# Scores of batch 1 moved into batch 0's attention phase on the ff banks, with earlier projections, stack loads and first score unit

A Trainium2 kernel in raw Bass, reviewed for correctness before it was run.

## The reference

~~~python
import numpy as np
import jax
import jax.numpy as jnp
def _softmax(x, axis=-1):
    return jax.nn.softmax(x, axis=axis)
def _gelu(x):
    return jax.nn.gelu(x, approximate=True)
def _silu(x):
    return jax.nn.silu(x)
def _sigmoid(x):
    return jax.nn.sigmoid(x)
def _layernorm(x, axis=-1, eps=1e-05):
    m = jnp.mean(x, axis=axis, keepdims=True)
    v = jnp.var(x, axis=axis, keepdims=True)
    return (x - m) / jnp.sqrt(v + eps)
def _scatter_add(tgt, idx, src, axis=0):
    return tgt.at[idx].add(src)
def _segment_sum(src, seg, n):
    return jax.ops.segment_sum(src, seg, n)
kernel_name = 'mk_seq_postln_d1_jaxref_r8_8ce2a7'
def setup_inputs(seed: int=0):
    np.random.seed(seed)
    _w = jnp.asarray
    def _L0_attn_setup():
        import jax, jax.numpy as jnp
        import numpy as np
        H = 16
        def _split_heads(x, h):
            B, T, D = x.shape
            return x.reshape(B, T, h, D // h).transpose(0, 2, 1, 3)
        key = jax.random.key(seed)
        ks = jax.random.split(key, 7)
        B, T, D = (2, 256, 256)
        s = 0.02
        return {'x': jax.random.normal(ks[0], (B, T, D), dtype=jnp.float32), 'Wq1': jax.random.normal(ks[1], (D, D), dtype=jnp.float32) * s, 'Wq2': jax.random.normal(ks[2], (D, D), dtype=jnp.float32) * s, 'Wk': jax.random.normal(ks[3], (D, D), dtype=jnp.float32) * s, 'Wv': jax.random.normal(ks[4], (D, D), dtype=jnp.float32) * s, 'Wlam': jax.random.normal(ks[5], (D, H), dtype=jnp.float32) * s, 'Wo': jax.random.normal(ks[6], (D, D), dtype=jnp.float32) * s}
    _L0_attn_in = _L0_attn_setup()
    def _L0_ffn_setup():
        import jax, jax.numpy as jnp
        import numpy as np
        HIDDEN = 256
        INTER = 1024
        MOE_INTER = 128
        N_ROUTED = 8
        NUM_LOCAL = 8
        TOP_K = 2
        B, S = (4, 256)
        def _mlp(x, gw, uw, dw):
            g = x @ gw.T
            u = x @ uw.T
            return g * jax.nn.sigmoid(g) * u @ dw.T
        key = jax.random.key(seed)
        ks = jax.random.split(key, 8)
        std = 0.02
        return {'hidden_states': jax.random.normal(ks[0], (B, S, HIDDEN), jnp.float32), 'router_weight': jax.random.normal(ks[1], (N_ROUTED, HIDDEN), jnp.float32) * std, 'sh_gate': jax.random.normal(ks[2], (INTER, HIDDEN), jnp.float32) * std, 'sh_up': jax.random.normal(ks[3], (INTER, HIDDEN), jnp.float32) * std, 'sh_down': jax.random.normal(ks[4], (HIDDEN, INTER), jnp.float32) * std, 'r_gate': jax.random.normal(ks[5], (MOE_INTER, HIDDEN), jnp.float32) * std, 'r_up': jax.random.normal(ks[6], (MOE_INTER, HIDDEN), jnp.float32) * std, 'r_down': jax.random.normal(ks[7], (HIDDEN, MOE_INTER), jnp.float32) * std}
    _L0_ffn_in = _L0_ffn_setup()
    _d = {'L0_attn_x': _L0_attn_in['x'], 'L0_attn_Wq1': _L0_attn_in['Wq1'], 'L0_attn_Wq2': _L0_attn_in['Wq2'], 'L0_attn_Wk': _L0_attn_in['Wk'], 'L0_attn_Wv': _L0_attn_in['Wv'], 'L0_attn_Wlam': _L0_attn_in['Wlam'], 'L0_attn_Wo': _L0_attn_in['Wo'], 'L0_ffn_router_weight': _L0_ffn_in['router_weight'], 'L0_ffn_sh_gate': _L0_ffn_in['sh_gate'], 'L0_ffn_sh_up': _L0_ffn_in['sh_up'], 'L0_ffn_sh_down': _L0_ffn_in['sh_down'], 'L0_ffn_r_gate': _L0_ffn_in['r_gate'], 'L0_ffn_r_up': _L0_ffn_in['r_up'], 'L0_ffn_r_down': _L0_ffn_in['r_down']}
    _x0 = _d['L0_attn_x']
    _d['L0_attn_x'] = jax.random.normal(jax.random.fold_in(jax.random.key(seed), 1), (8, 256, 256), dtype=_x0.dtype)
    del _x0
    return _d
def reference(L0_attn_x, L0_attn_Wq1, L0_attn_Wq2, L0_attn_Wk, L0_attn_Wv, L0_attn_Wlam, L0_attn_Wo, L0_ffn_router_weight, L0_ffn_sh_gate, L0_ffn_sh_up, L0_ffn_sh_down, L0_ffn_r_gate, L0_ffn_r_up, L0_ffn_r_down):
    def _L0_attn_ref(x, Wq1, Wq2, Wk, Wv, Wlam, Wo):
        import jax, jax.numpy as jnp
        import numpy as np
        H = 16
        def _split_heads(x, h):
            B, T, D = x.shape
            return x.reshape(B, T, h, D // h).transpose(0, 2, 1, 3)
        B, T, D = x.shape
        d = D // H
        q1 = _split_heads(x @ Wq1, H)
        q2 = _split_heads(x @ Wq2, H)
        k = _split_heads(x @ Wk, H)
        v = _split_heads(x @ Wv, H)
        q = jnp.concatenate([q1, q2], axis=1)
        k2 = jnp.repeat(k, 2, axis=1)
        v2 = jnp.repeat(v, 2, axis=1)
        scale = 1.0 / jnp.sqrt(jnp.asarray(d, dtype=x.dtype))
        scores = jnp.einsum('bhqd,bhkd->bhqk', q, k2) * scale
        causal = jnp.tril(jnp.ones((T, T), dtype=bool))
        scores = jnp.where(causal, scores, jnp.finfo(scores.dtype).min)
        p = jax.nn.softmax(scores, axis=-1)
        y = jnp.einsum('bhqk,bhkd->bhqd', p, v2)
        y1, y2 = (y[:, :H], y[:, H:])
        lam = jax.nn.sigmoid(x @ Wlam).transpose(0, 2, 1)[..., None]
        y = y1 - lam * y2
        y = y.transpose(0, 2, 1, 3).reshape(B, T, D)
        return y @ Wo
    def _L0_ffn_ref(hidden_states, router_weight, sh_gate, sh_up, sh_down, r_gate, r_up, r_down):
        import jax, jax.numpy as jnp
        import numpy as np
        HIDDEN = 256
        INTER = 1024
        MOE_INTER = 128
        N_ROUTED = 8
        NUM_LOCAL = 8
        TOP_K = 2
        B, S = (4, 256)
        def _mlp(x, gw, uw, dw):
            g = x @ gw.T
            u = x @ uw.T
            return g * jax.nn.sigmoid(g) * u @ dw.T
        Bsz, Seq, H = hidden_states.shape
        x = hidden_states.reshape(-1, H)
        logits = x.astype(jnp.float32) @ router_weight.astype(jnp.float32).T
        topk_vals, topk_idx = jax.lax.top_k(logits, TOP_K)
        topk_w = jax.nn.softmax(topk_vals, axis=-1)
        slot_mask = (topk_idx < NUM_LOCAL).astype(topk_w.dtype)
        comb_w = jnp.sum(topk_w * slot_mask, axis=-1).astype(x.dtype)
        shared = _mlp(x, sh_gate, sh_up, sh_down)
        routed = _mlp(x, r_gate, r_up, r_down) * comb_w[:, None]
        return (shared + routed).reshape(Bsz, Seq, H)
    x = L0_attn_x
    x = _layernorm(x + _L0_attn_ref(x, L0_attn_Wq1, L0_attn_Wq2, L0_attn_Wk, L0_attn_Wv, L0_attn_Wlam, L0_attn_Wo), axis=-1)
    x = _layernorm(x + _L0_ffn_ref(x, L0_ffn_router_weight, L0_ffn_sh_gate, L0_ffn_sh_up, L0_ffn_sh_down, L0_ffn_r_gate, L0_ffn_r_up, L0_ffn_r_down), axis=-1)
    return x
_drawn_inputs = setup_inputs
def setup_inputs(seed=0):
    import zlib
    import numpy as np
    out = dict(_drawn_inputs(seed))
    spreads = {}
    factors = {'L0_attn_Wq1': 8.0,
     'L0_attn_Wq2': 8.0,
     'L0_attn_Wk': 8.0,
     'L0_attn_Wv': 3.24,
     'L0_attn_Wlam': 8.0,
     'L0_attn_Wo': 3.257,
     'L0_ffn_router_weight': 64.0,
     'L0_ffn_r_gate': 4.858,
     'L0_ffn_r_up': 4.773,
     'L0_ffn_r_down': 4.764,
     'L0_ffn_sh_gate': 3.593,
     'L0_ffn_sh_up': 3.556,
     'L0_ffn_sh_down': 3.549}
    for name, (base, spread) in spreads.items():
        noise = np.random.default_rng([zlib.crc32(name.encode()), seed]).standard_normal(out[name].shape)
        drawn = base * np.exp(spread * noise) if base else spread * noise
        out[name] = jnp.asarray(drawn.astype(out[name].dtype))
    for name, factor in factors.items():
        out[name] = (out[name] * factor).astype(out[name].dtype)
    return out
~~~

## The kernel before

This version passed the check below.

Parts that the change does not touch are left out, as marked.

~~~python
from contextlib import ExitStack
import concourse.bass as bass
from concourse import mybir
P = 128
B, T, D = 8, 256, 256
HEADS = 16
HEAD_DIM = D // HEADS
QHEADS = 2 * HEADS
INTER, MOE_INTER, ROUTED = 1024, 128, 8
TT = T // P
DK = D // P
FF_UNITS = (INTER + MOE_INTER) // P
SHARED_UNITS = INTER // P
QK_BLOCKS = 3 * D // P
Q_BLOCKS = 2 * D // P
QK_JOBS = QK_BLOCKS // 2
Q_JOBS = Q_BLOCKS // 2
BLOCK_HEADS = P // HEAD_DIM
PROJ_COLS = 4 * D + HEADS
Q_PARTS = (0, 0, 0, 1, 1, 2)
K_PARTS = (0, 1, 2, 0, 1, 0)
SLOTS = len(Q_PARTS)
STACK_LOADS = 2 * SLOTS
STACK_ROWS = SLOTS * HEAD_DIM
MAX_PARTS = 2
GROUPS = 8
CONSTS = 6
ROUTER_STEPS = 5
LN_STEPS = 2 * TT
NORM1_STEPS = LN_STEPS
SCALE_STEPS = 4
SCALE_GROUP, SCALE_UNIT = 3, 2
LAST_STEPS = 3
V_COLS = 32
RING = 3
STACKS = 2
X_SLOTS = 3
REST_SLOTS = 2
HALF = P // 2
Q_TILES = T // HALF
KEY_BLOCKS = D // P
S_TILE_HEADS = (8, 4, 2, 2)
S_JOBS = tuple((i, j) for i, heads in enumerate(S_TILE_HEADS) for j in range(HEADS // heads))
S_UNITS = len(S_JOBS)
T_UNITS = 3 * GROUPS
DOWN_CHUNKS = 4
QK_AT = (3, 6, 10)
X1T_AT, ROUTER_AT, LOGIT_AT = 11, 15, 19
SHARED_AT, ROUTED_AT = (1, 5, 8, 12), 18
FF_FIRST, FF_MAX, FF_Y0, FF_Y1 = 0, range(1, 4), 7, 8
FF_SCORES = {1: 4, 3: 5, 5: 6}
PROJ_CHUNKS = QK_JOBS + 1
W_PROJ = PROJ_CHUNKS
W_OUT = W_PROJ + 1
W_ROUTER = W_OUT + 1
SCALE = float(HEAD_DIM) ** -0.5
NEG = -3.0e38
EPS = 1e-5
F32 = mybir.dt.float32
F32R = mybir.dt.float32r
BF16 = mybir.dt.bfloat16
ALU = mybir.AluOpType
ACT = mybir.ActivationFunctionType
AX_X = mybir.AxisListType.X
def build_layer(nc, x, xT, w_proj, w_out, w_gu, w_down, w_router, out):
    with ExitStack() as ctx:
        def sb(name, shape, dt=F32):
            return ctx.enter_context(nc.sbuf_tensor(name, shape, dt))
        def sem(name):
            return ctx.enter_context(nc.semaphore(name))
        scratch = nc.dram_tensor("qk_parts_dram", [3, HEAD_DIM, BLOCK_HEADS, QK_JOBS, 2 * T], BF16, kind="Internal").ap()
# ... lines 72 to 116 left out
        GU_PIECES = ((1, slice(0, gu_cols), prob_flat[:, DK * PROJ_COLS:DK * PROJ_COLS + gu_cols]),
                     (0, slice(0, yv_cols), yv[:, :, :].rearrange("p g t -> p (g t)")),
                     (0, slice(yv_cols, gu_cols), mlp_out[:, RING, 0:gu_cols - yv_cols]))
        DOWN_PIECES = ((slice(0, RING), mlp_out[:, 0:RING, :]), (slice(RING, 2 * RING), gate_t[:, :, :]),
                       (slice(2 * RING, FF_UNITS), h_full[:, :, :]))
        W_GATE_UP = len(GU_PIECES)
        W_DOWN = W_GATE_UP + len(DOWN_PIECES)
        def proj_chunk(c):
            return slice(c * 2 * P, (c + 1) * 2 * P if c < QK_JOBS else PROJ_COLS)
        ring = [ctx.enter_context(nc.psum_tensor(f"ring{k}", [P, 512], F32)) for k in range(RING)]
        ybank = [ctx.enter_context(nc.psum_tensor(f"ybank{k}", [P, 512], F32)) for k in range(2)]
        misc = ctx.enter_context(nc.psum_tensor("misc", [P, 512], F32))
        ff = [ctx.enter_context(nc.psum_tensor(f"ff{k}", [P, 512], F32)) for k in range(2)]
# ... lines 130 to 158 left out
        ATTN_STEPS = 1 + 3 * TT + NORM1_STEPS
        def is_first(b):
            return b == 0
        def rest_slot(b, n):
# ... lines 163 to 174 left out
        def qk_bank(b, n):
            return (ybank[0], ybank[1], misc if is_first(b) else ybank[0])[n]
        def load_part(queue, b, p):
            queue.wait_ge(parts_stored[p], (b + 1) * (16 * QK_JOBS))
            for s in range(SLOTS):
                rows = slice(s, STACK_ROWS, SLOTS)
                if Q_PARTS[s] == p:
                    queue.dma_start(q_stacks[b % STACKS][rows, :, :, :], scratch[p, :, :, 0:Q_JOBS, :]).then_inc(stack_loaded, 16)
                if K_PARTS[s] == p:
                    queue.dma_start(k_stacks[b % STACKS][rows, :, :, :].rearrange("p r h t -> p r (h t)"), scratch[p, :, :, Q_JOBS, :]).then_inc(stack_loaded, 16)
        block = ctx.enter_context(nc.Block())
        @block.sync
        def _(sp):
            def load_xt(b):
                if not is_first(b):
                    sp.wait_ge(xt_hi_done, b)
                    sp.wait_ge(xt_lo_done, b)
                sp.dma_start(xt_raw[:, :, :], xT[b].rearrange("(k p) t -> p k t", p=P)).then_inc(xt_loaded, 16)
            def store_part(b, n, p):
                sp.wait_ge((qk_h_done, qk_m_done, qk_l_done)[p], b * QK_JOBS + n + 1)
# ... lines 195 to 199 left out
            def load_stacks(b, parts):
                if b >= STACKS:
                    sp.wait_ge(t_full, (b - STACKS + 1) * T_UNITS)
                for p in parts:
                    load_part(sp, b, p)
            def load_max(b):
                for p, made in enumerate((max_h_done, max_l_done)):
                    sp.wait_ge(made, b + 1)
                    sp.dma_start(q_stacks[b % STACKS][STACK_ROWS + p:STACK_ROWS + p + 1, :, :, :], max_parts[:, p, :]).then_inc(max_loaded, 16)
            def load_x(b):
                if b >= X_SLOTS:
                    sp.wait_ge(out_stored, (b - X_SLOTS + 1) * 16)
                elif b > 0:
                    sp.wait_ge(w_lo_done, W_ROUTER)
                sp.dma_start(xz[b % X_SLOTS][:, :, :], x[b].rearrange("(t p) d -> p t d", p=P)).then_inc(x_loaded, 16)
            def store_out(b):
                sp.wait_ge(out_done, (b + 1) * TT)
                sp.dma_start(out[b].rearrange("(t p) d -> p t d", p=P), xz[b % X_SLOTS][:, :, :]).then_inc(out_stored, 16)
            def iteration(i, has_next=True, has_last=True):
                load_x(i)
                if has_next:
                    store_parts(i + 1, range(QK_JOBS))
                if i + 2 < B:
                    load_xt(i + 2)
                load_max(i)
                if has_next:
                    load_stacks(i + 1, range(3))
                if is_first(i):
                    for n, (units, raw) in enumerate(DOWN_PIECES):
                        sp.dma_start(raw, w_down.rearrange("(n p) d -> p n d", p=P)[:, units, :]).then_inc(wd_loaded[n], 16)
                if has_last:
                    store_out(i - 2)
            load_xt(0)
            for c in range(PROJ_CHUNKS):
                cols = proj_chunk(c)
                sp.dma_start(wp_raw[:, :, cols], w_proj[:, cols].rearrange("(k p) n -> p k n", p=P)).then_inc(wp_loaded[c], 16)
            sp.dma_start(wo_raw, w_out.rearrange("(k p) n -> p k n", p=P)).then_inc(wo_loaded, 16)
            sp.wait_ge(consts_made, 1)
            sp.dma_start(wr_raw[:, :, 0:ROUTED], w_router.rearrange("(k p) n -> p k n", p=P)).then_inc(wr_loaded, 16)
            for n, (k, cols, raw) in enumerate(GU_PIECES):
                sp.dma_start(raw, w_gu[k * P:(k + 1) * P, cols]).then_inc(wg_loaded[n], 16)
            for n, p in ((0, 0), (1, 0), (0, 1), (2, 0), (1, 1), (2, 1), (0, 2), (1, 2), (2, 2)):
                store_part(0, n, p)
            load_stacks(0, range(1, 3))
            load_xt(1)
            for i in range(B):
                iteration(i, has_next=i + 1 < B, has_last=i >= 2)
            store_out(B - 2)
            for t in range(TT):
                sp.wait_ge(out_done, (B - 1) * TT + t + 1)
                sp.dma_start(out[B - 1, t * P:(t + 1) * P, :], xz[(B - 1) % X_SLOTS][:, t, :]).then_inc(out_stored, 16)
            sp.wait_ge(out_stored, 16 * (B - 1 + TT))
        @block.gpsimd
        def _(pool):
# ... lines 254 to 273 left out
            pool.memset(v_ones[:, :, :, HEAD_DIM:HEAD_DIM + 1], 1.0).then_inc(consts_made, 1)
            def split_xt(b):
                pool.wait_ge(xt_hi_done, b + 1)
                pool.tensor_tensor(xt_lo[:, :, :], xt_raw[:, :, :], xt_hi[:, :, :].bitcast(F32), ALU.subtract).then_inc(xt_lo_done, 1)
# ... lines 278 to 313 left out
            def causal(b, groups):
                for g in groups:
                    first = prob[:, g % RING, 0:2, 0:T].rearrange("p x (i c) -> p x i c", i=2)
                    last = prob[:, g % RING, 2, :].rearrange("p (x i c) -> p x i c", x=2, i=2)
                    for units, v in ((2, first), (3, last)):
                        pool.wait_ge(exp_done, b * T_UNITS + 3 * g + units)
                        pool.affine_select(out=v, in_=v, compare_op=ALU.is_ge, fill=0.0, base=0,
                                           pattern=[[0, 2], [HALF, 2], [0, 2], [1, HALF]], channel_multiplier=-1).then_inc(causal_done, 1)
# ... lines 322 to 325 left out
            def add_routed(b):
# ... lines 327 to 329 left out
                pool.tensor_tensor(z[:, :, :], z[:, :, :], routed_out, ALU.add).then_inc(z2_done, TT)
            def iteration(i, has_next, has_prev, has_last):
                if has_next:
                    split_xt(i + 1)
# ... lines 334 to 376 left out
        def _(act):
            def copy(o, i):
                return nc.scalar.activation(o, i, ACT.Copy)
            def split_xt(b):
                act.wait_ge(xt_loaded, (b + 1) * 16)
                copy(xt_hi[:, :, :], xt_raw[:, :, :]).then_inc(xt_hi_done, 1)
# ... lines 383 to 396 left out
            def values(b, t):
                act.wait_ge(v_full, b * TT + t + 1)
                copy(v_ones[:, t, :, 0:HEAD_DIM], ring[1 + t][:, 0:D].rearrange("p (h d) -> p h d", h=HEADS)).then_inc(v_copied, 1)
                act.activation(lam_th[:, t, :], ring[1 + t][:, D:D + HEADS], ACT.Tanh, scale=0.5).then_inc(v_done, 1)
            def max_first(b):
                act.wait_ge(maxT_full, b + 1)
                if not is_first(b):
                    act.wait_ge(max_loaded, b * (16 * MAX_PARTS))
                copy(max_parts[:, 0, :], misc[0:HEADS * Q_TILES, 0:P]).then_inc(max_h_done, 1)
            def exps(b, g, units=range(3)):
                for u in units:
                    act.wait_ge(t_full, b * T_UNITS + 3 * g + u + 1)
                    if u == 0 and g >= RING:
                        act.wait_ge(pv_full, b * GROUPS + g - RING + 1)
                    act.activation(prob[:, g % RING, u, :], ring[u][:, :], ACT.Exp, scale=SCALE).then_inc(exp_done, 1)
            def gate_tanh(b, n):
                act.wait_ge(gu_full, b * FF_UNITS + n + 1)
                if is_first(b) and n == 0:
                    act.wait_ge(mlp_w_lo_done, W_DOWN)
                if n >= RING:
                    act.wait_ge(h_done, b * FF_UNITS + n - RING + 1)
                act.activation(gate_t[:, n % RING, :], ff[n % 2][:, 0:T], ACT.Tanh, scale=0.5).then_inc(gate_th_done, 1)
            def h_first(b, n):
                act.wait_ge(h_done, b * FF_UNITS + n + 1)
                copy(h_hi[:, n, :], h_full[:, n % RING, :]).then_inc(h_hi_done, 1)
            def mlp_units(b, units):
                for n in units:
# ... lines 424 to 435 left out
            def x1T_first(b):
                act.wait_ge(x1T_full, b + 1)
                copy(x1T_hi[:, :, :], misc[:, :].rearrange("p (k t) -> p k t", k=DK)).then_inc(x1T_hi_done, 1)
            def router(b, bank=ff[0]):
                act.wait_ge(logitT_full, b + 1)
                copy(logitT[:, :], bank[0:ROUTED, 0:T]).then_inc(logitT_done, 1)
            def router_exp(b):
                act.wait_ge(router_step, b * ROUTER_STEPS + 1)
                act.activation(comb[:, 1, :], comb[:, 0, :], ACT.Exp).then_inc(top_exp_done, 1)
            def copy_shared(b):
                act.wait_ge(shared_full, b + 1)
                if not is_first(b):
                    act.wait_ge(z2_shared_done, b)
                copy(shared_out, ff[1][:, :].rearrange("p (t d) -> p t d", t=TT)).then_inc(shared_copied, 1)
            def scale_routed(b):
                act.wait_ge(routed_full, b + 1)
                act.wait_ge(router_step, (b + 1) * ROUTER_STEPS)
                if not is_first(b):
                    act.wait_ge(z2_done, b * TT)
                for t in range(TT):
                    act.activation(routed_out[:, t, :], ff[0][:, t * D:(t + 1) * D], ACT.Copy,
                                   scale=comb[:, 5, t:t + 1]).then_inc(routed_copied, 1)
            def iteration(i, has_next, has_prev, has_last):
                if has_next:
                    split_xt(i + 1)
                    raw_part(i + 1, 0)
                    first_part(i + 1, 0)
                    second_part(i + 1, 0)
                    raw_part(i + 1, 1)
                    first_part(i + 1, 1)
                if has_prev:
                    first_norm(i - 1)
                if has_next:
                    second_part(i + 1, 1)
                    raw_part(i + 1, 2)
# ... lines 471 to 475 left out
                if has_last:
                    copy_shared(i - 2)
                if has_prev:
                    router(i - 1)
                if has_last:
                    scale_routed(i - 2)
                if has_prev:
                    router_exp(i - 1)
                    mlp_units(i - 1, (FF_FIRST,))
                max_first(i)
                if has_prev:
                    mlp_units(i - 1, FF_MAX)
                if is_first(i):
                    act.wait_ge(mlp_w_lo_done, 1)
                exps(i, 0)
                if has_prev:
                    h_first(i - 1, FF_MAX[-1])
                for g in range(1, GROUPS):
                    exps(i, g)
                    if has_prev and g in FF_SCORES:
# ... lines 496 to 520 left out
            split_weight(wp_hi[:, :, proj_chunk(QK_JOBS)], wp_raw[:, :, proj_chunk(QK_JOBS)], wp_loaded[QK_JOBS])
            second_part(0, 0)
            first_part(0, QK_JOBS - 1)
            for n in range(1, QK_JOBS):
                second_part(0, n)
            act.wait_ge(consts_made, CONSTS)
            for t in range(TT):
                values(0, t)
            load_part(act, 0, 0)
            split_weight(wo_hi[:, :, :], wo_raw, wo_loaded)
            split_weight(wr_hi[:, :, :], wr_raw, wr_loaded)
            for n, (k, cols, raw) in enumerate(GU_PIECES):
                split_weight(wg_hi[:, k, cols], raw, wg_loaded[n], mlp_w_hi_done)
            for i in range(B):
                iteration(i, i + 1 < B, i >= 1, i >= 2)
            first_norm(B - 1)
            x1T_first(B - 1)
            router(B - 1, ybank[1])
            mlp_units(B - 1, range(1))
# ... lines 540 to 543 left out
        def _(pe):
            def product(o, lhs_hi, lhs_lo, rhs_hi, rhs_lo, first, last):
                pe.matmul(o, lhs_lo, rhs_hi, start=first, stop=False)
                pe.matmul(o, lhs_hi, rhs_lo, start=False, stop=False)
                return pe.matmul(o, lhs_hi, rhs_hi, start=False, stop=last)
            def qk_job(b, n):
                if n == 0:
                    pe.wait_ge(xt_hi_done, b + 1)
# ... lines 552 to 576 left out
                                 k == 0, k == DK - 1)
                mm.then_inc(v_full, 1)
            def keys_of(b, rows, n, tokens):
                block, row = divmod(n, BLOCK_HEADS)
                return k_stacks[b % STACKS][rows, row, block, tokens]
            def q_pair(b, rows, n, columns):
                block, row = divmod(n, BLOCK_HEADS)
                return q_stacks[b % STACKS][rows, row, block, columns]
            def s_unit(b, u):
                if u == 0:
                    if not is_first(b):
                        pe.wait_ge(exp_done, b * T_UNITS - RING + 1)
                elif u < RING:
                    pe.wait_ge(v_done, b * TT + u)
                else:
                    pe.wait_ge(max_done, b * S_UNITS + u - RING + 1)
                bank = ring[u % RING]
                i, columns, keys = s_job(u)
                o = bank[:, 0:len(columns) * keys].rearrange("p (h k) -> p h k", k=keys)
                pe.matmul(o[:, :, keys - HALF:keys], ident_b[:, :], mask_b[:, :].unsqueeze(1).to_broadcast([P, len(columns), HALF]),
                          start=True, stop=False, skip_group_check=True)
                rows = slice(0, STACK_ROWS)
                for j, c in enumerate(columns):
                    row, block = spot(c)
                    mm = pe.matmul(o[:, j, :], q_stacks[b % STACKS][rows, row, block, i * P:(i + 1) * P], k_stacks[b % STACKS][rows, row, block, 0:keys],
                                   start=False, stop=True, skip_group_check=True)
                mm.then_inc(s_full, 1)
            def max_job(b, has_prev):
                pe.wait_ge(max_done, b * S_UNITS + S_UNITS)
                if has_prev:
                    pe.wait_ge(x1T_lo_done, b)
                mm = pe.transpose(misc[0:HEADS * Q_TILES, 0:P], neg_max[:, :, :].rearrange("p c i -> p (c i)"), ident[:, :])
                mm.then_inc(maxT_full, 1)
            def t_group(b, g):
                rows = slice(0, STACK_ROWS + MAX_PARTS)
                for u in range(3):
                    if g == 0:
                        pe.wait_ge(max_done, b * S_UNITS + S_UNITS - RING + u + 1)
                    else:
                        pe.wait_ge(exp_done, b * T_UNITS + 3 * (g - 1) + u + 1)
                    if u < 2:
                        n = 2 * g + u
                        mm = pe.matmul(ring[u][:, :], keys_of(b, rows, n, slice(0, P)), q_pair(b, rows, n, slice(0, 2 * T)), start=True, stop=True)
                    else:
                        for j in range(2):
                            n = 2 * g + j
                            mm = pe.matmul(ring[u][:, j * T:(j + 1) * T], keys_of(b, rows, n, slice(P, T)), q_pair(b, rows, n, slice(T, 2 * T)),
                                           start=True, stop=True)
                    mm.then_inc(t_full, 1)
            def pv_group(b, g, has_next):
                bank = ybank[g % 2]
                if g >= 2:
                    pe.wait_ge(yv_done, b * GROUPS + g - 1)
                elif has_next:
                    n = (QK_JOBS - 1, 1)[g]
# ... lines 632 to 637 left out
                for t in range(TT):
                    pe.wait_ge(causal_done, b * (2 * GROUPS) + 2 * g + t + 1)
                    for j in range(4):
                        if t == 0:
# ... lines 642 to 647 left out
            def y_jobs(b, t):
                for k, (done, full) in enumerate(((y1_done, y1_full), (y2_done, y2_full))):
                    if t == 0:
                        pe.wait_ge(yv_done, b * GROUPS + (k + 1) * (GROUPS // 2))
                        pe.wait_ge(yv_done, b * GROUPS + GROUPS - 1 + k)
                    else:
                        pe.wait_ge(done, b * TT + t)
# ... lines 655 to 657 left out
            def yT_job(b):
                pe.wait_ge(max_l_done, b + 1)
                for t in range(TT):
                    pe.wait_ge(y_done, b * TT + t + 1)
# ... lines 662 to 670 left out
                    pe.wait_ge(w_lo_done, W_OUT)
                for t in range(TT):
                    q = slice(t * P, (t + 1) * P)
                    for k in range(DK):
                        mm = product(ybank[0][:, t * D:(t + 1) * D], yT_hi[:, k, q], yT_lo[:, k, q], wo_hi[:, k, :], wo_lo[:, k, :],
                                     k == 0, k == DK - 1)
                mm.then_inc(wo_full, 1)
            def x1T_job(b):
                pe.wait_ge(yT_lo_done, b + 1)
                for t in range(TT):
                    pe.wait_ge(x1_done, b * TT + t + 1)
                    for k in range(DK):
                        mm = pe.transpose(misc[:, k * T + t * P:k * T + (t + 1) * P], xz[b % X_SLOTS][:, t, k * P:(k + 1) * P], ident[:, :])
                mm.then_inc(x1T_full, 1)
            def gu_units(b, units, router_first=True):
                for n in units:
                    if n == 0:
                        pe.wait_ge(x1T_hi_done, b + 1)
                        pe.wait_ge(x1T_lo_done, b + 1)
# ... lines 690 to 707 left out
                    mm.then_inc(gu_full, 1)
            def router_job(b, bank=ff[0]):
                pe.wait_ge(x1T_hi_done, b + 1)
                pe.wait_ge(x1T_lo_done, b + 1)
# ... lines 712 to 718 left out
                mm.then_inc(logitT_full, 1)
            def logit_job(b, bank=ff[1]):
                if not is_first(b) and bank is ff[1]:
                    pe.wait_ge(shared_copied, b)
# ... lines 723 to 725 left out
                mm.then_inc(logit_full, 1)
            def down(bank, t, units, first, last):
                for n in units:
                    q = slice(t * P, (t + 1) * P)
                    mm = product(bank[:, t * D:(t + 1) * D], h_hi[:, n, q], h_lo[:, n, q], wd_hi[:, n, :], wd_lo[:, n, :],
                                 n == first, n == last)
                return mm
            def shared_chunk(b, c, bank=ff[1]):
                half = SHARED_UNITS * TT // DOWN_CHUNKS
                t, n = divmod(c * half, SHARED_UNITS)
# ... lines 736 to 738 left out
                if c == DOWN_CHUNKS - 1:
                    mm.then_inc(shared_full, 1)
            def routed_job(b, bank=ff[0]):
                if bank is ff[0]:
                    pe.wait_ge(logitT_done, b + 2)
                pe.wait_ge(h_lo_done, (b + 1) * FF_UNITS)
                for t in range(TT):
                    mm = down(bank, t, range(SHARED_UNITS, FF_UNITS), SHARED_UNITS, FF_UNITS - 1)
                mm.then_inc(routed_full, 1)
            def iteration(i, has_next, has_prev, has_last):
                if i == 2:
                    pe.wait_ge(mlp_w_lo_done, W_DOWN)
                pe.wait_ge(stack_loaded, (i + 1) * (16 * STACK_LOADS))
                for u in range(S_UNITS):
                    s_unit(i, u)
                    if has_next and u in QK_AT:
                        qk_job(i + 1, QK_AT.index(u))
                    if has_last and u in SHARED_AT:
                        shared_chunk(i - 2, SHARED_AT.index(u))
                    if has_prev and u == X1T_AT:
                        x1T_job(i - 1)
                    if has_prev and u == ROUTER_AT:
                        router_job(i - 1)
                    if has_last and u == ROUTED_AT:
                        routed_job(i - 2)
                    if has_prev and u == LOGIT_AT:
                        logit_job(i - 1)
                if has_prev:
                    gu_units(i - 1, (FF_FIRST,))
                max_job(i, has_prev)
                if has_prev:
                    gu_units(i - 1, FF_MAX)
                pe.wait_ge(max_loaded, (i + 1) * (16 * MAX_PARTS))
                for g in range(GROUPS + 2):
                    if g < GROUPS:
                        t_group(i, g)
                    if g in FF_SCORES and has_prev:
                        gu_units(i - 1, (FF_SCORES[g],))
                    if g >= 2:
                        pv_group(i, g - 2, has_next)
                y_jobs(i, 0)
                if has_prev:
                    gu_units(i - 1, (FF_Y0,))
                y_jobs(i, 1)
                if has_prev:
                    gu_units(i - 1, (FF_Y1,))
                if has_next:
                    v_job(i + 1, 0)
                yT_job(i)
                if has_next:
                    v_job(i + 1, 1)
                wo_job(i)
            for n in range(QK_JOBS):
                qk_job(0, n)
            pe.wait_ge(w_hi_done, W_PROJ)
            pe.wait_ge(w_lo_done, W_PROJ)
            for t in range(TT):
                v_job(0, t)
            pe.wait_ge(consts_made, CONSTS)
            for i in range(B):
                iteration(i, i + 1 < B, i >= 1, i >= 2)
            for c in range(DOWN_CHUNKS - 1):
# ... lines 801 to 816 left out
        def _(dve):
            def stepper(semaphore, done):
                count = [done]
                def step(ins):
                    count[0] = count[0] + 1
                    ins.then_inc(semaphore, 1)
                def settle():
                    dve.wait_ge(semaphore, count[0])
                return step, settle
            def norm_stats(which, z, step, settle):
                for t in range(TT):
                    step(dve.bn_stats(ln_stats[:, which, t, :], z[:, t, :]))
            def norm_mean(which, step, settle):
                settle()
                for t in range(TT):
                    step(dve.bn_aggr(ln_mv[:, which, t, :], ln_stats[:, which, t, :]))
            def split_xt(b):
                dve.wait_ge(xt_hi_done, b + 1)
                dve.tensor_tensor(xt_lo[:, :, :], xt_raw[:, :, :], xt_hi[:, :, :].bitcast(F32), ALU.subtract).then_inc(xt_lo_done, 1)
            def qk_rest(b, n):
                dve.wait_ge(qk_h_done, b * QK_JOBS + n + 1)
                if n >= REST_SLOTS:
                    dve.wait_ge(qk_l_done, n + 1 - REST_SLOTS)
                dve.tensor_tensor(psum_order(rest_slot(b, n)), psum_order(qk_bank(b, n)[:, :]), part_order(0, n), ALU.subtract).then_inc(qk_rest_done, 1)
            def row_max(b, u):
                dve.wait_ge(s_full, b * S_UNITS + u + 1)
                i, columns, keys = s_job(u)
                dve.tensor_reduce(neg_max[:, columns.start:columns.stop, i], ring[u % RING][:, 0:len(columns) * keys].rearrange("p (h k) -> p h k", k=keys),
                                  AX_X, ALU.max,
                                  negate=True).then_inc(max_done, 1)
            def max_second(b):
                dve.wait_ge(max_h_done, b + 1)
                dve.tensor_tensor(max_parts[:, 1, :], misc[0:HEADS * Q_TILES, 0:P], max_parts[:, 0, :], ALU.subtract).then_inc(max_l_done, 1)
            def mlp_unit(b, n):
                dve.wait_ge(gate_th_done, b * FF_UNITS + n + 1)
                dve.scalar_tensor_tensor(gate_t[:, n % RING, :], gate_t[:, n % RING, :], 1.0, ff[n % 2][:, 0:T], ALU.add,
                                         ALU.mult).then_inc(gate_done, 1)
                dve.wait_ge(gate_done, b * FF_UNITS + n + 1)
                if n >= RING:
                    dve.wait_ge(h_lo_done, b * FF_UNITS + n - RING + 1)
                dve.scalar_tensor_tensor(h_full[:, n % RING, :], gate_t[:, n % RING, :], 0.5, ff[n % 2][:, T:2 * T], ALU.mult,
                                         ALU.mult).then_inc(h_done, 1)
            def evacuate_pv(b, g):
                dve.wait_ge(pv_full, b * GROUPS + g + 1)
                dve.tensor_copy(yv[:, g, :], ybank[g % 2][:, 0:T]).then_inc(yv_done, 1)
            def normalize_y(b, t, step, settle):
                def heads(bank):
                    return bank[:, :].rearrange("p (h c) -> p h c", c=V_COLS)
                def wide(r):
# ... lines 866 to 886 left out
            def add_input(b):
# ... lines 888 to 891 left out
                dve.wait_ge(z1_done, b + 1)
            def x1T_second(b):
                dve.wait_ge(x1T_hi_done, b + 1)
                dve.tensor_tensor(x1T_lo[:, :, :], misc[:, :].rearrange("p (k t) -> p k t", k=DK), x1T_hi[:, :, :].bitcast(F32),
                                  ALU.subtract).then_inc(x1T_lo_done, 1)
            def router_top(b, step, bank=ff[1]):
                dve.wait_ge(logit_full, b + 1)
                for t in range(TT):
                    dve.max(top8[:, t, :], bank[:, t * ROUTED:(t + 1) * ROUTED]).then_inc(top_done, 1)
                dve.wait_ge(top_done, (b + 1) * TT)
                step(dve.tensor_tensor(comb[:, 0, :], top8[:, :, 1], top8[:, :, 0], ALU.subtract))
            def router_sum(b, step, settle):
                dve.wait_ge(top_exp_done, b + 1)
                step(dve.tensor_scalar(comb[:, 2, :], comb[:, 1, :], 1.0, None, ALU.add))
# ... lines 906 to 910 left out
                step(dve.tensor_tensor(comb[:, 5, :], comb[:, 3, :], comb[:, 4, :], ALU.add))
            def add_shared(b, bank=ff[1]):
                z = xz[b % X_SLOTS]
                dve.wait_ge(shared_full, b + 1)
                dve.tensor_tensor(z[:, :, :], bank[:, :].rearrange("p (t d) -> p t d", t=TT), z[:, :, :], ALU.add).then_inc(z2_shared_done, 1)
            def add_routed(b, bank=ff[0]):
                z = xz[b % X_SLOTS]
                dve.wait_ge(routed_full, b + 1)
                dve.wait_ge(z2_shared_done, b + 1)
                dve.wait_ge(router_step, (b + 1) * ROUTER_STEPS)
                for t in range(TT):
                    dve.scalar_tensor_tensor(z[:, t, :], bank[:, t * D:(t + 1) * D], comb[:, 5, t:t + 1], z[:, t, :], ALU.mult,
                                             ALU.add).then_inc(z2_done, 1)
            def second_norm_start(b, step, settle):
                dve.wait_ge(z2_done, (b + 1) * TT)
                norm_stats(1, xz[b % X_SLOTS], step, settle)
                norm_mean(1, step, settle)
            def second_norm_end(b):
                dve.wait_ge(norm2_scale, 2 * (b + 1))
                z = xz[b % X_SLOTS]
                for t in range(TT):
                    dve.tensor_scalar(z[:, t, :], z[:, t, :], ln_mv[:, 1, t, 0:1], ln_t[:, 1, 1, t:t + 1], ALU.subtract,
                                      ALU.mult).then_inc(out_done, 1)
            def last_tile(t, step, settle):
                z = xz[(B - 1) % X_SLOTS][:, t, :]
                one = slice(t, t + 1)
# ... lines 937 to 945 left out
                step(dve.bn_aggr(ln_mv[:, 1, t, :], ln_stats[:, 1, t, :]))
                dve.wait_ge(last_scale, 2 * (t + 1))
                dve.tensor_scalar(z, z, ln_mv[:, 1, t, 0:1], ln_t[:, 1, 1, one], ALU.subtract, ALU.mult).then_inc(out_done, 1)
            def iteration(i, has_prev, has_last):
                attn = stepper(attn_step, i * ATTN_STEPS)
                router_steps = stepper(router_step, (i - 1) * ROUTER_STEPS)
                norm2 = stepper(norm2_step, (i - 2) * LN_STEPS)
                if has_prev:
                    before = stepper(attn_step, i * ATTN_STEPS - NORM1_STEPS + TT)
                for u in range(S_UNITS):
                    row_max(i, u)
                    if has_prev:
                        if u == 0:
                            norm_mean(0, *before)
                        if u - 2 == X1T_AT:
                            x1T_second(i - 1)
                        if u - 1 == LOGIT_AT:
                            router_top(i - 1, router_steps[0])
                if has_prev:
                    mlp_unit(i - 1, FF_FIRST)
                max_second(i)
                attn[0](dve.tensor_scalar(lam[:, :, :], lam_th[:, :, :], 0.5, 0.5, ALU.mult, ALU.add))
                if has_prev:
                    for n in FF_MAX:
                        mlp_unit(i - 1, n)
                        if n == FF_MAX[0]:
                            router_sum(i - 1, *router_steps)
                for g in range(GROUPS):
                    if g == 0 and is_first(i):
                        dve.wait_ge(mlp_w_lo_done, W_GATE_UP)
                    if has_prev and g + 1 in FF_SCORES:
                        mlp_unit(i - 1, FF_SCORES[g + 1])
                    evacuate_pv(i, g)
                    if has_last:
                        if g == 0:
                            second_norm_start(i - 2, *norm2)
                        elif g == SCALE_GROUP + 2:
                            second_norm_end(i - 2)
                normalize_y(i, 0, *attn)
                if has_prev:
                    mlp_unit(i - 1, FF_Y0)
                normalize_y(i, 1, *attn)
                if has_prev:
                    mlp_unit(i - 1, FF_Y1)
                yT_second(i)
                add_input(i)
                norm_stats(0, xz[i % X_SLOTS], *attn)
            def split_weight(n, lo, raw, hi):
                dve.wait_ge(w_hi_done, n)
                dve.tensor_tensor(lo, raw, hi.bitcast(F32), ALU.subtract).then_inc(w_lo_done, 1)
            def split_mlp_weight(n, lo, raw, hi):
                dve.wait_ge(mlp_w_hi_done, n)
                dve.tensor_tensor(lo, raw, hi.bitcast(F32), ALU.subtract).then_inc(mlp_w_lo_done, 1)
            split_xt(0)
            for c in range(QK_JOBS):
                split_weight(c + 1, wp_lo[:, :, proj_chunk(c)], wp_raw[:, :, proj_chunk(c)], wp_hi[:, :, proj_chunk(c)])
# ... lines 1002 to 1030 left out
_OUT = ((B, T, D), "float32")
def kernel(**inputs):
# ... lines 1033 to 1051 left out
    args = {n: nc.dram_tensor(n, v.shape, mybir.dt.from_np(v.dtype), kind="ExternalInput").ap() for n, v in arrays.items()}
    out = nc.dram_tensor("out", _OUT[0], F32, kind="ExternalOutput").ap()
# ... lines 1054 to 1056 left out
~~~

## The change

The change fills pipeline bubbles at the start of the kernel and between batches. Batch 1's score units run on the idle `ff` banks while batch 0 is in its exp and PV groups, so iteration 1 needs no score phase. Batch 1's QK projections are issued before batch 0's scores, with `load_xt(1)` and `split_xt(1)` pulled forward. For every later batch, score unit 0 is issued before the previous batch's output projection.

~~~diff
--- before.py
+++ after.py
@@ -49,8 +49,10 @@
 SHARED_AT, ROUTED_AT = (1, 5, 8, 12), 18
 FF_FIRST, FF_MAX, FF_Y0, FF_Y1 = 0, range(1, 4), 7, 8
 FF_SCORES = {1: 4, 3: 5, 5: 6}
 PROJ_CHUNKS = QK_JOBS + 1
+EARLY = 1
+EARLY_STEP = 2
 W_PROJ = PROJ_CHUNKS
 W_OUT = W_PROJ + 1
 W_ROUTER = W_OUT + 1
 SCALE = float(HEAD_DIM) ** -0.5
@@ -181,8 +183,13 @@
                 if Q_PARTS[s] == p:
                     queue.dma_start(q_stacks[b % STACKS][rows, :, :, :], scratch[p, :, :, 0:Q_JOBS, :]).then_inc(stack_loaded, 16)
                 if K_PARTS[s] == p:
                     queue.dma_start(k_stacks[b % STACKS][rows, :, :, :].rearrange("p r h t -> p r (h t)"), scratch[p, :, :, Q_JOBS, :]).then_inc(stack_loaded, 16)
+        def s_bank(b, u):
+            return ff[u % 2] if b == EARLY else ring[u % RING]
+        def early_units(step):
+            last = GROUPS + 1
+            return range(step * EARLY_STEP, S_UNITS if step == last else (step + 1) * EARLY_STEP)
         block = ctx.enter_context(nc.Block())
         @block.sync
         def _(sp):
             def load_xt(b):
@@ -216,15 +223,20 @@
                 sp.wait_ge(out_done, (b + 1) * TT)
                 sp.dma_start(out[b].rearrange("(t p) d -> p t d", p=P), xz[b % X_SLOTS][:, :, :]).then_inc(out_stored, 16)
             def iteration(i, has_next=True, has_last=True):
                 load_x(i)
+                if i == EARLY:
+                    load_max(i)
                 if has_next:
                     store_parts(i + 1, range(QK_JOBS))
                 if i + 2 < B:
                     load_xt(i + 2)
-                load_max(i)
+                if i not in (0, EARLY):
+                    load_max(i)
                 if has_next:
                     load_stacks(i + 1, range(3))
+                if is_first(i):
+                    load_max(i)
                 if is_first(i):
                     for n, (units, raw) in enumerate(DOWN_PIECES):
                         sp.dma_start(raw, w_down.rearrange("(n p) d -> p n d", p=P)[:, units, :]).then_inc(wd_loaded[n], 16)
                 if has_last:
@@ -237,12 +249,12 @@
             sp.wait_ge(consts_made, 1)
             sp.dma_start(wr_raw[:, :, 0:ROUTED], w_router.rearrange("(k p) n -> p k n", p=P)).then_inc(wr_loaded, 16)
             for n, (k, cols, raw) in enumerate(GU_PIECES):
                 sp.dma_start(raw, w_gu[k * P:(k + 1) * P, cols]).then_inc(wg_loaded[n], 16)
+            load_xt(1)
             for n, p in ((0, 0), (1, 0), (0, 1), (2, 0), (1, 1), (2, 1), (0, 2), (1, 2), (2, 2)):
                 store_part(0, n, p)
             load_stacks(0, range(1, 3))
-            load_xt(1)
             for i in range(B):
                 iteration(i, has_next=i + 1 < B, has_last=i >= 2)
             store_out(B - 2)
             for t in range(TT):
@@ -455,10 +467,13 @@
                 for t in range(TT):
                     act.activation(routed_out[:, t, :], ff[0][:, t * D:(t + 1) * D], ACT.Copy,
                                    scale=comb[:, 5, t:t + 1]).then_inc(routed_copied, 1)
             def iteration(i, has_next, has_prev, has_last):
+                if i == EARLY:
+                    max_first(i)
                 if has_next:
-                    split_xt(i + 1)
+                    if has_prev:
+                        split_xt(i + 1)
                     raw_part(i + 1, 0)
                     first_part(i + 1, 0)
                     second_part(i + 1, 0)
                     raw_part(i + 1, 1)
@@ -481,9 +496,10 @@
                     scale_routed(i - 2)
                 if has_prev:
                     router_exp(i - 1)
                     mlp_units(i - 1, (FF_FIRST,))
-                max_first(i)
+                if i != EARLY:
+                    max_first(i)
                 if has_prev:
                     mlp_units(i - 1, FF_MAX)
                 if is_first(i):
                     act.wait_ge(mlp_w_lo_done, 1)
@@ -526,8 +542,9 @@
             act.wait_ge(consts_made, CONSTS)
             for t in range(TT):
                 values(0, t)
             load_part(act, 0, 0)
+            split_xt(1)
             split_weight(wo_hi[:, :, :], wo_raw, wo_loaded)
             split_weight(wr_hi[:, :, :], wr_raw, wr_loaded)
             for n, (k, cols, raw) in enumerate(GU_PIECES):
                 split_weight(wg_hi[:, k, cols], raw, wg_loaded[n], mlp_w_hi_done)
@@ -582,16 +599,19 @@
             def q_pair(b, rows, n, columns):
                 block, row = divmod(n, BLOCK_HEADS)
                 return q_stacks[b % STACKS][rows, row, block, columns]
             def s_unit(b, u):
-                if u == 0:
+                if b == EARLY:
+                    if u > 1:
+                        pe.wait_ge(max_done, b * S_UNITS + u - 1)
+                elif u == 0:
                     if not is_first(b):
                         pe.wait_ge(exp_done, b * T_UNITS - RING + 1)
                 elif u < RING:
                     pe.wait_ge(v_done, b * TT + u)
                 else:
                     pe.wait_ge(max_done, b * S_UNITS + u - RING + 1)
-                bank = ring[u % RING]
+                bank = s_bank(b, u)
                 i, columns, keys = s_job(u)
                 o = bank[:, 0:len(columns) * keys].rearrange("p (h k) -> p h k", k=keys)
                 pe.matmul(o[:, :, keys - HALF:keys], ident_b[:, :], mask_b[:, :].unsqueeze(1).to_broadcast([P, len(columns), HALF]),
                           start=True, stop=False, skip_group_check=True)
@@ -609,9 +629,14 @@
                 mm.then_inc(maxT_full, 1)
             def t_group(b, g):
                 rows = slice(0, STACK_ROWS + MAX_PARTS)
                 for u in range(3):
-                    if g == 0:
+                    if g == 0 and b == EARLY:
+                        if u == 0:
+                            pe.wait_ge(exp_done, b * T_UNITS - RING + 1)
+                        else:
+                            pe.wait_ge(v_done, b * TT + u)
+                    elif g == 0:
                         pe.wait_ge(max_done, b * S_UNITS + S_UNITS - RING + u + 1)
                     else:
                         pe.wait_ge(exp_done, b * T_UNITS + 3 * (g - 1) + u + 1)
                     if u < 2:
@@ -676,8 +701,10 @@
                                      k == 0, k == DK - 1)
                 mm.then_inc(wo_full, 1)
             def x1T_job(b):
                 pe.wait_ge(yT_lo_done, b + 1)
+                if b + 1 == EARLY:
+                    pe.wait_ge(max_l_done, EARLY + 1)
                 for t in range(TT):
                     pe.wait_ge(x1_done, b * TT + t + 1)
                     for k in range(DK):
                         mm = pe.transpose(misc[:, k * T + t * P:k * T + (t + 1) * P], xz[b % X_SLOTS][:, t, k * P:(k + 1) * P], ident[:, :])
@@ -744,15 +771,28 @@
                 pe.wait_ge(h_lo_done, (b + 1) * FF_UNITS)
                 for t in range(TT):
                     mm = down(bank, t, range(SHARED_UNITS, FF_UNITS), SHARED_UNITS, FF_UNITS - 1)
                 mm.then_inc(routed_full, 1)
+            def first_scores(b):
+                pe.wait_ge(stack_loaded, (b + 1) * (16 * STACK_LOADS))
+                s_unit(b, 0)
             def iteration(i, has_next, has_prev, has_last):
                 if i == 2:
                     pe.wait_ge(mlp_w_lo_done, W_DOWN)
-                pe.wait_ge(stack_loaded, (i + 1) * (16 * STACK_LOADS))
-                for u in range(S_UNITS):
-                    s_unit(i, u)
-                    if has_next and u in QK_AT:
+                if not has_prev:
+                    for n in range(QK_JOBS):
+                        qk_job(i + 1, n)
+                    first_scores(i)
+                if i == EARLY:
+                    for n in range(QK_JOBS):
+                        qk_job(i + 1, n)
+                    x1T_job(i - 1)
+                    router_job(i - 1)
+                    logit_job(i - 1)
+                for u in range(S_UNITS if i != EARLY else 0):
+                    if u > 0:
+                        s_unit(i, u)
+                    if has_next and has_prev and u in QK_AT:
                         qk_job(i + 1, QK_AT.index(u))
                     if has_last and u in SHARED_AT:
                         shared_chunk(i - 2, SHARED_AT.index(u))
                     if has_prev and u == X1T_AT:
@@ -764,17 +804,24 @@
                     if has_prev and u == LOGIT_AT:
                         logit_job(i - 1)
                 if has_prev:
                     gu_units(i - 1, (FF_FIRST,))
-                max_job(i, has_prev)
+                if i != EARLY:
+                    max_job(i, has_prev)
                 if has_prev:
                     gu_units(i - 1, FF_MAX)
                 pe.wait_ge(max_loaded, (i + 1) * (16 * MAX_PARTS))
                 for g in range(GROUPS + 2):
                     if g < GROUPS:
                         t_group(i, g)
                     if g in FF_SCORES and has_prev:
                         gu_units(i - 1, (FF_SCORES[g],))
+                    if i + 1 == EARLY:
+                        if g == 0:
+                            first_scores(i + 1)
+                        for u in early_units(g):
+                            if u > 0:
+                                s_unit(i + 1, u)
                     if g >= 2:
                         pv_group(i, g - 2, has_next)
                 y_jobs(i, 0)
                 if has_prev:
@@ -786,9 +833,13 @@
                     v_job(i + 1, 0)
                 yT_job(i)
                 if has_next:
                     v_job(i + 1, 1)
+                    if i + 1 != EARLY:
+                        first_scores(i + 1)
                 wo_job(i)
+                if i + 1 == EARLY:
+                    max_job(i + 1, False)
             for n in range(QK_JOBS):
                 qk_job(0, n)
             pe.wait_ge(w_hi_done, W_PROJ)
             pe.wait_ge(w_lo_done, W_PROJ)
@@ -840,9 +891,9 @@
                 dve.tensor_tensor(psum_order(rest_slot(b, n)), psum_order(qk_bank(b, n)[:, :]), part_order(0, n), ALU.subtract).then_inc(qk_rest_done, 1)
             def row_max(b, u):
                 dve.wait_ge(s_full, b * S_UNITS + u + 1)
                 i, columns, keys = s_job(u)
-                dve.tensor_reduce(neg_max[:, columns.start:columns.stop, i], ring[u % RING][:, 0:len(columns) * keys].rearrange("p (h k) -> p h k", k=keys),
+                dve.tensor_reduce(neg_max[:, columns.start:columns.stop, i], s_bank(b, u)[:, 0:len(columns) * keys].rearrange("p (h k) -> p h k", k=keys),
                                   AX_X, ALU.max,
                                   negate=True).then_inc(max_done, 1)
             def max_second(b):
                 dve.wait_ge(max_h_done, b + 1)
@@ -951,27 +1002,41 @@
                 router_steps = stepper(router_step, (i - 1) * ROUTER_STEPS)
                 norm2 = stepper(norm2_step, (i - 2) * LN_STEPS)
                 if has_prev:
                     before = stepper(attn_step, i * ATTN_STEPS - NORM1_STEPS + TT)
-                for u in range(S_UNITS):
-                    row_max(i, u)
-                    if has_prev:
-                        if u == 0:
-                            norm_mean(0, *before)
-                        if u - 2 == X1T_AT:
+                if not has_prev:
+                    row_max(i, 0)
+                else:
+                    norm_mean(0, *before)
+                if i == EARLY:
+                    max_second(i)
+                    x1T_second(i - 1)
+                    router_top(i - 1, router_steps[0])
+                else:
+                    for u in range(1, S_UNITS):
+                        row_max(i, u)
+                        if has_prev and u - 2 == X1T_AT:
                             x1T_second(i - 1)
-                        if u - 1 == LOGIT_AT:
+                        if has_prev and u - 1 == LOGIT_AT:
                             router_top(i - 1, router_steps[0])
                 if has_prev:
                     mlp_unit(i - 1, FF_FIRST)
-                max_second(i)
+                if i != EARLY:
+                    max_second(i)
                 attn[0](dve.tensor_scalar(lam[:, :, :], lam_th[:, :, :], 0.5, 0.5, ALU.mult, ALU.add))
                 if has_prev:
                     for n in FF_MAX:
                         mlp_unit(i - 1, n)
                         if n == FF_MAX[0]:
                             router_sum(i - 1, *router_steps)
+                if i + 1 == EARLY:
+                    for step in range(2):
+                        for u in early_units(step):
+                            row_max(i + 1, u)
                 for g in range(GROUPS):
+                    if i + 1 == EARLY:
+                        for u in early_units(g + 2):
+                            row_max(i + 1, u)
                     if g == 0 and is_first(i):
                         dve.wait_ge(mlp_w_lo_done, W_GATE_UP)
                     if has_prev and g + 1 in FF_SCORES:
                         mlp_unit(i - 1, FF_SCORES[g + 1])
@@ -987,8 +1052,10 @@
                 normalize_y(i, 1, *attn)
                 if has_prev:
                     mlp_unit(i - 1, FF_Y1)
                 yT_second(i)
+                if i + 1 < B and i + 1 != EARLY:
+                    row_max(i + 1, 0)
                 add_input(i)
                 norm_stats(0, xz[i % X_SLOTS], *attn)
             def split_weight(n, lo, raw, hi):
                 dve.wait_ge(w_hi_done, n)
~~~

## The check

The check is the build for the chip, then a run in the instruction-level simulator with its race detector on. The run must end, and the outputs must be finite and agree with the reference within bounds. The ways it can end:

A. it passes
B. a data race: two accesses to the same memory (SBUF, PSUM or DRAM) that nothing orders, a PSUM bank conflict among them
C. a semaphore race: a wait that different increments can meet, or an increment or clear that is not ordered with a wait and can change what the wait sees
D. deadlock or hang: instructions wait on each other for ever, whether the build finds the cycle, the simulator stops, or the run times out
E. NaN or inf turns up in an output or on the way
F. wrong values: finite, but they differ from the reference by more than the check allows
G. a read of memory that was never written or still holds another tile's data, or an access out of bounds
H. the build refuses the kernel: no space, an operand or instruction that the hardware rules do not allow, or a check of the builder such as low-precision accumulation
I. the chip stops the program with an error

## The review, before the run

**Early units, counts.** `early_units` gives steps 0..8 two units each and step 9 units 18..21, 22 in all. PE walks steps 0..9. DVE does steps 0 and 1 first, then `early_units(g + 2)` before each `evacuate_pv`. The two orders agree. `s_unit(1, u)` waits `max_done >= 22 + u - 1`, which is `row_max(1, u-2)`, the previous reader of `ff[u % 2]`. Safe.

**Ring.**
- `t_group(1, 0)` waits `exp_done >= 22`, then `v_done >= 3` and `>= 4`. This also covers `v_ones`.
- `s_unit(b, 0)` before `wo_job` uses `ring[0]` after `exp_done >= 24b - 2`, while `v_job` uses `ring[1]` and `ring[2]`. Safe.

**misc.** The order is now yT(0), max(1), x1T(0), yT(1).
- `max_job(1, False)` follows `wo_job(0)`, which needs `yT_lo`.
- `x1T_job(0)` has the new `max_l_done` wait.
- yT(1) follows `gu_units(0, ...)`, which waits on both x1T semaphores.

Safe.

**neg_max, max_parts, lam.** `max_second(0)` on DVE precedes every `row_max(1, ·)`. `max_first(1)` waits `max_loaded >= 32`. `lam(1)` has no wait of its own, but `max_second(1)` waits on `max_first(1)`. On ACT that should follow `values(1, ·)`, whose call site is hidden.

**xt.** `split_xt(1)` follows `values(0, 1)`, so `v_full` protects `xt_hi`. Pool's `xt_lo` follows `xt_hi_done`. ACT's earlier parts of batch 0 precede `split_xt(1)`, so `qk_job(1, ·)` finds its ybanks read out.

**Deadlock.** `load_max(0)` now waits for batch 1's stack loads. These need only `qk_job(1, ·)`, ACT and Pool, all ahead of PE's `max_loaded` wait. No cycle found.

**ybank[0].** `row_max(i+1, 0)` now precedes `add_input(i)`. The `max_done` wait in `s_unit(i, 3)` therefore no longer proves that `add_input(i-1)` has read `ybank[0]` before `qk_job(i+1, 0)`. Iteration 1 has no such wait at all. This is safe only if the unseen part of `qk_job` waits `z1_done`, which is plausible.

**Least trusted: the DRAM `scratch` and `stack_loaded` for batch 0.** `scratch` has one copy for all batches. `store_part(1, n, p)` overwrites what `load_part(·, 0, p)` reads, and only `stack_loaded` reports that those loads finished.

Before, PE waited `stack_loaded >= 192` at the top of iteration 0 and issued `qk_job(1, 0)` only at u = 3. Every batch 1 store waits `qk_h_done` or its siblings, so it came after the loads.

Now PE runs `for n in range(QK_JOBS): qk_job(i + 1, n)` and only then `first_scores(i)`, which holds that wait. The chain `xt_hi_done` → `qk_job(1, 0)` → raw and first parts → `qk_h_done >= 4` → `store_part(1, 0, 0)` passes no completion of a batch 0 stack load. ACT issues `load_part(act, 0, 0)` earlier, but issuing is not finishing. SP issues its part 1 and 2 loads, then `load_x(0)`, then the stores.

The loads sit partly on the ACT queue and the stores on SP. The Trainium skill's DMA page says that even one queue does not order a later DMA behind an earlier one, and that only the completion semaphore does. Batch 0's stack loads total about 2.4 MB, so real overlap is plausible too.

An explicit wait in `store_part` or `store_parts` would close this. Five lines are hidden there. One DMA plus a four-line `store_parts` with two loops fills them exactly, and the old code did not need the wait.

The same gap lets batch 1's `stack_loaded` increments reach 192 unordered with PE's batch 0 wait. That would be a semaphore race, but those loads come after the offending stores. For b >= 2, `first_scores(b-1)` precedes `qk_job(b, ·)`, so only the first trip is exposed.

**Numerics, shapes.** Unchanged. The mask matmul opens each `ff` bank with `start=True`.

Chances: A 0.20, B 0.58, C 0.12, D 0.03, E 0.01, F 0.03, G 0.01, H 0.01, I 0.01.

Forecast: B

## The result

The version failed with a data race.

~~~text
RaceCondition: Single-core race (core 0)
WRITE(qk_parts_dram) without proper synchronization with prior op READ(qk_parts_dram) that updates stack_loaded to 80, but this WRITE only waited on stack_loaded >= 0. Both are SDMA packets (numbered per (queue, engine) ring, over the whole run, in the order their producers registered them): prior is packets on HWDGE queue of Activation (qActDynamicHW) engines 0,1,2,3,4,5,6,7,8,9,10,11,12,13,14,15 (#3 on engine 0); current is packets on HWDGE queue of SP (qSPDynamicHW) engines 0,1,2,3,4,5,6,7 (#27 on engine 0): different DMA queues, and nothing but a waited semaphore orders packets across queu [cut]
Prior Instruction I-1168 : ACT DMACopy out=[dt.bfloat16@q_stack0_set+16384:[[49152, 16], [1024, 8], [1, 1024]]] in=[dt.bfloat16@qk_parts_dram_set:[[1536, 128], [1, 1], [1, 1024]]] queue=qActDynamicHW mode=Copy oob_is_err=True cce_op=AluOpType.bypass single_packet=False ant_dge_precooked=False  update:S[stack_loaded]+=16
Current Instruction I-94 :  SP DMACopy wait:S[qk_h_done]>=4 out=[dt.bfloat16@qk_parts_dram_set:[[1536, 8], [12288, 16], [1, 512]]] in=[dt.bfloat16@parts_set:[[4608, 128], [1, 1], [1, 512]]] queue=qSPDynamicHW mode=Copy oob_is_err=True cce_op=AluOpType.bypass single_packet=False ant_dge_precooked=False  update:S[parts0_stored]+=16
~~~

## The repair

A later version passed the same check. Against the failing version:

~~~diff
--- before.py
+++ after.py
@@ -220,18 +220,20 @@
                     sp.wait_ge(w_lo_done, W_ROUTER)
                 sp.dma_start(xz[b % X_SLOTS][:, :, :], x[b].rearrange("(t p) d -> p t d", p=P)).then_inc(x_loaded, 16)
             def store_out(b):
                 sp.wait_ge(out_done, (b + 1) * TT)
                 sp.dma_start(out[b].rearrange("(t p) d -> p t d", p=P), xz[b % X_SLOTS][:, :, :]).then_inc(out_stored, 16)
             def iteration(i, has_next=True, has_last=True):
                 load_x(i)
                 if i == EARLY:
                     load_max(i)
+                if is_first(i):
+                    sp.wait_ge(stack_loaded, 16 * STACK_LOADS)
                 if has_next:
                     store_parts(i + 1, range(QK_JOBS))
                 if i + 2 < B:
                     load_xt(i + 2)
                 if i not in (0, EARLY):
                     load_max(i)
                 if has_next:
                     load_stacks(i + 1, range(3))
                 if is_first(i):
~~~

## Why

**The two accesses.** The current instruction is the SP store with `wait:S[qk_h_done]>=4`. `store_part` waits `b * QK_JOBS + n + 1` and `QK_JOBS` is 3, so a wait of 4 on `qk_h_done` is `store_part(1, 0, 0)`. It writes part 0, job 0 of `scratch` (`qk_parts_dram`).

The prior instruction is an ACT copy into `q_stack0_set+16384`. One stack row holds 8 × 2 × 512 = 8192 elements, so the offset is row 2. That is slot s = 2, whose `Q_PARTS[2]` is 0. It is one of the loads of `load_part(act, 0, 0)`, and it reads jobs 0 and 1 of part 0. Job 0 is exactly what the store overwrites.

**What used to order them.** `scratch` has a single copy, used by every batch. The loads report completion only through `stack_loaded`: 12 loads of 16, so 192 for batch 0.

Before the change, PE executed `pe.wait_ge(stack_loaded, (i + 1) * (16 * STACK_LOADS))` at the top of iteration 0. It issued `qk_job(1, 0)` only at u = 3, the first entry of `QK_AT`. The store waits for work derived from that job. So the store was ordered after the loads through PE, although no printed line of SP's program waits on `stack_loaded`.

**What the change removed.** The wait moved into `first_scores`. In iteration 0 the new order on PE is:

- `for n in range(QK_JOBS): qk_job(i + 1, n)`
- then `first_scores(i)`

The projections of batch 1 now run ahead of the only printed wait for batch 0's `stack_loaded`. `load_xt(1)` and `split_xt(1)` were also moved forward, so their input is ready early.

ACT issues `load_part(act, 0, 0)` earlier in its program than its work on batch 1. That orders the issue of the load and not its end. The store's chain therefore reaches SP with no wait on `stack_loaded` in it, and the tool says so: `this WRITE only waited on stack_loaded >= 0`. The two copies sit on different queues, `qActDynamicHW` and `qSPDynamicHW`.

**The repair.** It adds two lines to SP's `iteration`, before `store_parts(i + 1, ...)`:

`if is_first(i): sp.wait_ge(stack_loaded, 16 * STACK_LOADS)`

SP now waits until all 12 loads of batch 0 have landed before it issues any store of batch 1. This cures the fault, because the wait is on real completion of the reads.

It cannot block itself. SP's own six loads, `load_stacks(0, range(1, 3))`, come before the loop. ACT's six wait in `load_part` for the `store_part(0, n, 0)` stores, which SP issued earlier still, and ACT reaches them before its own loop.

The wait is needed only on the first trip. `first_scores(1)` runs in iteration 0, before the `qk_job(2, n)` calls of iteration 1. For later batches `first_scores(i + 1)` runs in iteration i, before the projections of batch i + 2. Both lines of the repair belong to this fault, and nothing else was changed.

The same wait also keeps batch 1's increments of `stack_loaded` from being mixed with batch 0's while PE waits for 192. No run reported that as an error of its own.

**Not settled.** Moving PE's batch 0 wait back ahead of `qk_job(1, n)` should restore the old order too (not run). It would delay the projections that the change set out to issue early. The message names one pair. Other batch 0 loads and batch 1 stores share the gap, but the run stopped at the first.

## On a chip

It could do harm on a chip: the Trainium skill's page "DMA: Bandwidth & Descriptors" says that only the full completion semaphore orders dependent DMAs, so the store of batch 1 may overwrite `scratch` while a batch 0 load still reads it, and batch 0's query or key stacks would silently hold batch 1 data. Whether the timing would let the overlap happen is not shown.

## The review in hindsight

The review named the fault, the letter, the store `store_part(1, 0, 0)`, and `load_part(act, 0, 0)`, the group of six loads that holds the other instruction. The deciding step was to treat `scratch` as one buffer shared by all batches and ask what still told the writer that the reads were over. It found that the old order ran only through PE, then that `qk_job(i + 1, n)` now precedes `first_scores(i)`, and wrote that "issuing is not finishing".

It also limited the exposure correctly to the first trip, and the repair guards only that trip.

One support was inferred and not read. That the hidden lines of `store_part` and `store_parts` held no wait on `stack_loaded` was inferred from how many lines would fit and from the old code not needing such a wait. The tool's `stack_loaded >= 0` confirmed the inference.

The worry about `ybank[0]` was left open. The repaired version passed without touching it, so no race was found there.

## What to carry to other kernels

When a wait, or work that stood behind it, is moved, list every access that the wait ordered, including those on engines that never named the semaphore and relied on it through a chain. A buffer reused by every batch needs a path from the completion of its last read to its next write. Where the reader and the writer are DMAs on different queues, that path must pass through a waited semaphore that shows the read complete, since earlier issue does not give it. Check the first trip separately when a pipeline's prologue is reordered, because the steady state may still be safe.
